# A change to a kernel

A Trainium2 kernel in raw Bass. Each change is traced through the code before it is run; then its result is given, and at the end why.

## The inputs

From the reference program:

~~~python
kernel_name = 'mk_prb_d1_jaxref_r8_9cd6d6'
~~~

The reference program's inputs, by name, type and shape:

~~~text
L0_attn_x: float32 [32, 256, 128]
L0_attn_W_x: float32 [256, 128]
L0_attn_b_x: float32 [256]
L0_attn_W_g: float32 [256, 128]
L0_attn_b_g: float32 [256]
L0_attn_conv_w: float32 [256, 1, 3]
L0_attn_conv_b: float32 [256]
L0_attn_A_raw: float32 [256, 16]
L0_attn_B_ssm: float32 [256, 16]
L0_attn_C_ssm: float32 [256, 16]
L0_attn_W_dt: float32 [256, 128]
L0_attn_b_dt: float32 [256]
L0_attn_W_out: float32 [128, 256]
L0_attn_b_out: float32 [128]
L0_attn_ln_g: float32 [128]
L0_attn_ln_b: float32 [128]
L0_ffn_W1: float32 [8, 128, 512]
L0_ffn_b1: float32 [8, 512]
L0_ffn_W2: float32 [8, 512, 128]
L0_ffn_b2: float32 [8, 128]
~~~

## The kernel

This version passes the check below. Parts that the changes do not touch are left out, as marked.

~~~python
from contextlib import ExitStack
import concourse.bass as bass
from concourse import mybir
ALU = mybir.AluOpType
ACT = mybir.ActivationFunctionType
AX_X = mybir.AxisListType.X
F32 = mybir.dt.float32
F32R = mybir.dt.float32r
BF16 = mybir.dt.bfloat16
I32 = mybir.dt.int32
U32 = mybir.dt.uint32
P = 128
Q = 32
NQ = P // Q
FT = 256
EPS = 1e-5
SOFT = 20.0
DT_MIN, DT_MAX = 0.001, 2.0
ROUND = 12582912.0
def ssm_moe_layer(nc, x, W_x, b_x, W_g, b_g, conv_w, conv_b, A_raw, B_ssm, C_ssm, W_dt, b_dt,
                  W_out, b_out, ln_g, ln_b, W1, b1, W2, b2, out):
    B, L, D = x.shape
    H, S = A_raw.shape
    E, _, DFF = W1.shape
    assert D == P and H % P == 0 and DFF % P == 0 and L % P == 0
    NTOK = B * L
    NT = NTOK // P
    HB = H // P
    KB = DFF // P
    NC = L // Q
    BC = B * NC
    CH = 512
    NCH = NTOK // CH
    TPC = CH // P
    NG = P // NQ
    NPAIR = HB * NG // 2
    PPB = NG // 2
    MAXT = (NTOK + E * (FT - 1)) // FT
    ROWS = (MAXT + 4) * FT
    PIECES = [0, NT // 8, NT // 2, NT]
    QT = len(PIECES) - 1
    NACT = [6, 12, 23]
    XT8 = NT // 8
    GB = 4
    NGATE = B // GB
    FH = FT // P
    CUT = [0, 4, 6, 8, 10, 12, 14, 16]
    NF = len(CUT) - 1
    NYP = 8
    NLOW = 3
    with ExitStack() as ctx:
        def sb(name, shape, dt=F32):
            return ctx.enter_context(nc.sbuf_tensor(name, shape, dt))
        def sem(name):
            return ctx.enter_context(nc.semaphore(name))
        xs_dram = nc.dram_tensor("sorted_tokens", [ROWS, D], F32).ap()
        ys_dram = nc.dram_tensor("sorted_outputs", [ROWS, D], F32).ap()
        xn_dram = nc.dram_tensor("normalised_tokens", [NTOK, D], F32).ap()
        RA = sb("RA", [P, NTOK])
        RB = sb("RB", [P, HB, NTOK])
        RC = sb("RC", [P, HB, NTOK])
        XN = RA[:, :].rearrange("p (t d) -> p t d", d=D)
        UT = [RA[:, :].rearrange("p (g c) -> p g c", g=NG), RC[:, 0, :].rearrange("p (g c) -> p g c", g=NG)]
        YT = [RC[:, 1, :], RA[:, :]]
        INTRA = RB[:, 0, 0:NTOK // 2].rearrange("p (g m) -> p g m", m=2 * Q)
        NGRP = HB * NG
        INJ = RB[:, 1, 0:NGRP * NQ * S].rearrange("p (g m) -> p g m", m=NQ * S)
        READ = RB[:, 1, NGRP * NQ * S:NGRP * NQ * S + NPAIR * P].rearrange("p (r m) -> p r m", m=P)
        RR = sb("RR", [P, 7 * CH], F32R)
        NSLOT = 4
# ... lines 71 to 73 left out
        needr = sb("needr", [1, MAXT + 4], I32)
        xh = [RR[:, s * CH:(s + 1) * CH] for s in range(2)]
        xl = [RR[:, (2 + s) * CH:(3 + s) * CH] for s in range(2)]
        PW = RR[:, 4 * CH:4 * CH + 2 * 3 * HB * P].rearrange("p (v j m) -> p v j m", v=2, m=P)
        W1h = [RR[:, o * DFF:(o + 1) * DFF] for o in (0, 1, 4)]
        W1l = [RR[:, o * DFF:(o + 1) * DFF] for o in (2, 3, 5)]
        XT = sb("XT", [P, 2 * FT], F32R)
        XTX = sb("XTX", [P, 4 * FT])
        XTF, XSIN = XTX[:, 0:2 * FT], XTX[:, 2 * FT:4 * FT]
        NTT = MAXT + 3
        TEXP = 25
        assert TEXP < NTOK // FT
        AR = sb("AR", [P, 11 * CH])
        ZERO = AR[:, 0:2 * CH]
        mb = [AR[:, (2 + s) * CH:(3 + s) * CH] for s in range(2)]
        eb = [AR[:, (4 + s) * CH:(5 + s) * CH] for s in range(2)]
        junk = AR[:, 6 * CH:7 * CH]
        W2S = [AR[:, s * DFF:(s + 1) * DFF].rearrange("p (k d) -> p k d", k=KB) for s in range(3)]
        RAWX = sb("RAWX", [P, DFF])
        W1RAW = [AR[:, 3 * CH:4 * CH], AR[:, 9 * CH:10 * CH], AR[:, 10 * CH:11 * CH], RAWX[:, :]]
        def raw_slot(k):
            return k + 1 if k < 2 else 0 if k % 2 == 0 else 3
        def raw_loads(k):
            return sum(raw_slot(j) == raw_slot(k) for j in range(k + 1))
        HID = [AR[:, (4 + 2 * n) * CH:(6 + 2 * n) * CH].rearrange("p (k t) -> p k t", k=KB) for n in range(2)]
        YSB = AR[:, 8 * CH:9 * CH]
        TG = AR[:, 9 * CH:11 * CH]
        identity = sb("identity", [P, P])
        vrows = sb("vrows", [8 + E * KB, P])
        VC = sb("VC", [P, 8 + E * KB])
# ... lines 104 to 125 left out
        acc1 = sb("acc1", [P, HB, NCH])
        acc2 = sb("acc2", [P, HB, NCH])
        sumx = sb("sumx", [P, NCH])
        sumt = sb("sumt", [P, 1])
        dtv = sb("dtv", [P, HB, 2])
        mean = sb("mean", [P, NT])
        rstd = sb("rstd", [P, NT])
# ... lines 133 to 136 left out
        epst, softc, c15, rnd = (consts[:, n:n + 1] for n in range(4))
        cmask = sb("cmask", [P, B * NC], BF16)
        A32 = sb("A32", [P, NPAIR])
        AP2 = sb("AP2", [P, 2, NPAIR])
        half4 = sb("half4", [P, 2, NQ])
        half = sb("half", [P, 2])
        jv = sb("jv", [P, Q + 1])
        jr = sb("jr", [P, Q])
        VG = (1, 3, 11, 12, 13, 15)
        def scaled(g):
            by_v = sum(v <= g for v in VG)
            return g + 1 - by_v, by_v
        wmean = sb("wmean", [P, HB + 1])
        fs = [[sb(f"fs{n}_{k}", [P, 16]) for n in range(5)] for k in range(3)]
        o = [0]
        def carve(region, n, dt=F32):
            a = region[:, o[0]:o[0] + n]
            o[0] += n
            return a if dt == F32 else a.bitcast(dt)
        RC1 = RC[:, 1, :]
        WRAW = carve(RC1, (3 * HB + HB) * D).rearrange("p (j d) -> p j d", d=D)
        WT = carve(RC1, 3 * HB * P)
        WOP = carve(RC1, HB * P).rearrange("p (b h) -> p b h", b=HB)
        ST = carve(RC1, NT * 6).rearrange("p (t k) -> p t k", k=6)
# ... lines 161 to 163 left out
        OH = carve(RC1, E * NT // 2, BF16)
        PI = carve(RC1, E * NT)
        PA = carve(RC1, E * NT)
        ONE = carve(RC1, E * NT)
        NUL = carve(RC1, P // 2, BF16)
        ONEB = carve(RC1, P // 2, BF16)
# ... lines 170 to 175 left out
        EX = carve(RC1, NS2).rearrange("p (b s j) -> p b s j", b=HB, s=S)
        ER = carve(RC1, HB * S * Q).rearrange("p (b s j) -> p b s j", b=HB, s=S)
        KP = carve(RC1, HB * (2 * Q - 1)).rearrange("p (b j) -> p b j", b=HB)
        TA = carve(RC1, HB * (Q + 1) * Q)
        TB = carve(RC1, HB * (Q + 1) * Q)
        D0 = [AR[:, 0:2 * BC], RAWX[:, :]]
        SX = [AR[:, 2 * (n + 1) * BC:2 * (n + 2) * BC] for n in range(2)]
        NDUO = NPAIR // 2
        DPB = PPB // 2
        TB8 = 8
        NB8 = NT // TB8
        TC = TB8 * D
        def batch(region, k):
            return region[:, k * TC:(k + 1) * TC].rearrange("p (t d) -> p t d", d=D)
        NAR = NB8 // 2
        GA = [batch(AR[:, 3 * CH:], n) for n in range(NAR)] + [batch(RB[:, 0, NTOK // 2:], n) for n in range(NB8 - NAR)]
        TH = NTOK // 4
        VV = [batch(RB[:, 1, o4:], k) for o4 in (0, 2 * TH, TH, 3 * TH) for k in range(2)]
        assert NB8 == 8 and NG * P == NTOK // 2 and NG * NQ * S == NTOK // 4 and PPB * P == NTOK // 4
        PS = ctx.enter_context(nc.psum_tensor("PS", [P, 8, 512], F32))
        ps = [PS[:, n, :] for n in range(8)]
        XB = [batch(RC[:, 1, :], NB8 - NAR + n) for n in range(NAR - 1)] + [batch(XTX[:, :], 0)] + [batch(RB[:, 0, :], n) for n in range(NB8 - NAR)]
        def vpsum(t):
            return ps[(t // 4) % 8][:, (t % 4) * D:(t % 4 + 1) * D]
        def vv(t):
            return VV[t // TB8][:, t % TB8, :]
# ... lines 202 to 232 left out
        s_fily = sem("sorted_outputs_cleared")
# ... lines 234 to 258 left out
        s_asp = sem("a_softplus_input")
        s_asq = sem("a_softplus_done")
        s_earg = sem("exponents_ready")
        s_eexp = sem("decays_ready")
        s_jv = sem("iotas_ready")
        s_mat = sem("matrices_ready")
        s_w1 = [sem(f"w1_loaded_{s}") for s in range(4)]
        s_w2 = [sem(f"w2_loaded_{s}") for s in range(3)]
        s_ws = sem("w1_split")
        s_b2 = sem("b2_pair_ready")
        s_xs = sem("sorted_tile_loaded")
        s_tt = sem("sorted_tile_transposed")
        s_xtr = sem("sorted_tile_in_place")
# ... lines 272 to 299 left out
        ZR = 2 * CH // D
        XSR = ROWS // P
        NZ = -(-XSR // ZR)
        YR = (ROWS - NTOK) // P
        NY = -(-YR // ZR)
# ... lines 305 to 314 left out
        NSMALL = len(small)
        def slot(i):
            return bass.ds((i & 1) * FT, FT)
        def tile_of(region, i):
            return region[:, slot(i)].rearrange("p (h d) -> p h d", h=FH)
        def gate_cols(n):
            return slice(n * GB * L, (n + 1) * GB * L)
        def expert_bounds(eng):
            eng.wait_ge(s_bnd, 1)
            return [0, *nc.values_load_multi_w_load_instructions(tsi[0:1, :], engines=(eng.engine,), min_val=1, max_val=MAXT)[1]]
        block = ctx.enter_context(nc.Block())
        @block.sync
        def _(sp):
# ... lines 328 to 333 left out
            for n in range(NZ):
                w = min(ZR, XSR - n * ZR) * D
                sp.dma_start(xs_z[:, n * ZR * D:n * ZR * D + w], ZERO[:, 0:w]).then_inc(s_fill, 16)
            for n in range(NY):
                w = min(ZR, YR - n * ZR) * D
                sp.dma_start(ys_dram[NTOK:ROWS, :].rearrange("(p r) d -> p (r d)", p=P)[:, n * ZR * D:n * ZR * D + w],
                             ZERO[:, 0:w]).then_inc(s_fily, 16)
            for k in range(2):
                sp.dma_start(W1RAW[raw_slot(k)], W1[k]).then_inc(s_w1[raw_slot(k)], 16)
            sp.wait_ge(s_nrm, QT)
            sp.wait_ge(s_nra, QT)
            def store_xn(c):
                if c >= 2:
                    sp.wait_ge(s_xt[c % 2], c // 2)
                sp.dma_start(xn_v[:, c * TPC:(c + 1) * TPC, :], XN[:, c * TPC:(c + 1) * TPC, :]).then_inc(s_xnd, 16)
            def load_w1(k):
                sp.dma_start(W1RAW[raw_slot(k)], W1[k % E]).then_inc(s_w1[raw_slot(k)], 16)
            def load_w2(k):
                sp.dma_start(W2S[k % 3], W2[k % E].rearrange("(k p) d -> p k d", p=P)).then_inc(s_w2[k % 3], 16)
                sp.dma_start(b2s[:, k % 3, :], b2[k % E:k % E + 1, :].broadcast_to([P, D])).then_inc(s_w2[k % 3], 16)
            for c in range(6):
                store_xn(c)
# ... lines 356 to 361 left out
            def wait_rows(i):
                sp.wait_ge(s_ready, sp.value_load(needr[0:1, i], min_val=1, max_val=NT))
            def load_tile(t):
                for q in range(NQ):
                    part = xs_v[q][t] if isinstance(t, int) else xs_v[q][bass.ds(t, 1)].rearrange("o b k a -> b (o k) a")
                    sp.dma_start(XSIN[Q * q:Q * q + Q, slot(t)].rearrange("p (k a) -> p k a", a=Q), part).then_inc(s_xs, 16)
            wait_rows(slice(0, 1))
            load_tile(0)
            sp.wait_ge(s_fill, 16 * NZ)
            sp.wait_ge(s_fily, 16 * NY)
            for s in range(2):
                load_w2(s)
            wait_rows(slice(1, 2))
            sp.wait_ge(s_xs, 16 * NQ)
            load_tile(1)
            for c in range(12, NCH):
                store_xn(c)
            sp.wait_ge(s_tt, 1)
            wait_rows(slice(2, 3))
            sp.wait_ge(s_xs, 2 * 16 * NQ)
            load_tile(2)
            for hb in range(HB):
# ... lines 384 to 388 left out
            sp.wait_ge(s_tt, 2)
            wait_rows(slice(3, 4))
            sp.wait_ge(s_xs, 3 * 16 * NQ)
            load_tile(3)
            for g in range(E):
# ... lines 394 to 402 left out
                with sp.Fori(bounds[g], bounds[g + 1]) as i:
                    sp.wait_ge(s_xs, i * (16 * NQ) + 4 * 16 * NQ)
                    sp.sem_inc(s_step2, 1)
                    sp.wait_ge(s_tt, i + 3)
                    sp.sem_inc(s_step2, 1)
                    wait_rows(bass.ds(i + 4, 1))
                    sp.sem_inc(s_step2, 1)
                    load_tile(i + 4)
# ... lines 411 to 413 left out
                    sp.sem_inc(s_step2, 1)
                    sp.dma_start(ys_v[bass.ds(i, 1)].rearrange("o p h d -> p (o h) d"), tile_of(YSB, i)).then_inc(s_yst, 16)
            def load_x(n):
                sp.dma_start(XB[n], x_v[:, n * TB8:(n + 1) * TB8, :]).then_inc(s_xg[n], 16)
            def load_xn(n):
                sp.dma_start(VV[n], xn_v[:, n * TB8:(n + 1) * TB8, :]).then_inc(s_xr[n], 16)
            sp.wait_ge(s_xs, bounds[E] * (16 * NQ) + 4 * 16 * NQ)
            sp.sem_inc(s_step2, 1)
            sp.wait_ge(s_tt, bounds[E] + 3)
# ... lines 423 to 451 left out
        def _(pool):
            nc.gpsimd.memset(ZERO, 0.0).then_inc(s_zero, 1)
            nc.gpsimd.iota(jv[:, :], [[1, Q + 1]], base=0, channel_multiplier=0,
                           allow_small_or_imprecise_dtypes=True).then_inc(s_jv, 1)
            nc.gpsimd.iota(jr[:, :], [[-1, Q]], base=Q - 1, channel_multiplier=0,
                           allow_small_or_imprecise_dtypes=True).then_inc(s_jv, 1)
            nc.gpsimd.memset(identity[:, :], 0.0).then_inc(s_const, 1)
            nc.gpsimd.memset(NUL, 0.0).then_inc(s_const, 1)
            nc.gpsimd.memset(cmask[:, :], 1.0).then_inc(s_const, 1)
# ... lines 461 to 488 left out
            def prepare(g):
                pool.wait_ge(s_w2[g % 3], 32 * (g // 3 + 1))
                pool.wait_ge(s_w2[(g + 1) % 3], 32 * ((g + 1) // 3 + 1))
                if g >= 1:
                    pool.wait_ge(s_yad, bounds[g])
                nc.gpsimd.tensor_tensor(b2p[:, :], b2s[:, g % 3, :], b2s[:, (g + 1) % 3, :], ALU.add).then_inc(s_b2, 1)
                pool.wait_ge(s_b2, 3 * g + 1)
                nc.gpsimd.tensor_scalar(b2p[:, :], b2p[:, :], 0.5, 0.0, ALU.mult, ALU.add).then_inc(s_b2, 1)
                pool.wait_ge(s_b2, 3 * g + 2)
                pool.wait_ge(s_small, 16 * NSMALL)
                nc.gpsimd.tensor_tensor(b2p[:, :], b2p[:, :], lnb[:, :], ALU.add).then_inc(s_b2, 1)
                pool.wait_ge(s_b2, 3 * g + 3)
# ... lines 501 to 516 left out
            def low_part(i):
                pool.wait_ge(s_xtr, i + 1)
                nc.gpsimd.tensor_tensor(XT[:, FT:2 * FT], XTF[:, slot(i)], XT[:, 0:FT].bitcast(F32), ALU.subtract
                                        ).then_inc(s_xlo, 1)
# ... lines 521 to 555 left out
        def _(act):
# ... lines 557 to 562 left out
            def quarter(q):
                act.wait_ge(s_lnv, q + 1)
                c = slice(PIECES[q], PIECES[q + 1])
                nc.scalar.activation(lt[5][:, c], lt[1][:, c], ACT.Ln, bias=epst).then_inc(s_act, 1)
                act.wait_ge(s_act, q + 1)
                nc.scalar.activation(rstd[:, c], lt[5][:, c], ACT.Exp, scale=-0.5).then_inc(s_lny, 1)
            def high(s, i):
                act.wait_ge(s_xt[s], i + 1)
                if not isinstance(i, int) or i:
                    act.wait_ge(s_pr[2][HB - 1], i * 2 + (s - 1))
                nc.scalar.activation(xh[s], ps[s], ACT.Copy, accum_out=sumx[:, bass.ds(i * 2 + s, 1)]).then_inc(s_hi[s], 1)
            def normalise(q):
                act.wait_ge(s_nmr, q + 1)
                for t in range(PIECES[q + 1] - NACT[q], PIECES[q + 1]):
                    if t == NT - 12:
                        high(0, 0)
                        high(1, 0)
                    ins = nc.scalar.activation(XN[:, t, :], XN[:, t, :], ACT.Identity, scale=rstd[:, t:t + 1],
                                               bias=nmr[:, t:t + 1])
                ins.then_inc(s_nra, 1)
            def weights():
                act.wait_ge(s_wt, 4 * HB)
                PWH = PW[:, 0, :, :].rearrange("p j m -> p (j m)")
                for b, n in ((0, 4 * P), (1, 2 * P)):
                    w = slice(b * 4 * P, b * 4 * P + n)
                    nc.scalar.activation(WT[:, w], ps[b][:, 0:n], ACT.Copy).then_inc(s_wr, 1)
                    nc.scalar.activation(PWH[:, w], ps[b][:, 0:n], ACT.Copy).then_inc(s_wh, 1)
                nc.scalar.activation(WoT[:, :, :].rearrange("p b d -> p (b d)"), ps[3][:, 2 * P:4 * P], ACT.Copy).then_inc(s_wo, 1)
# ... lines 591 to 598 left out
            def gate_input(c):
                for hb in range(HB):
                    act.wait_ge(s_pr[2][hb], c + 1)
                    nc.scalar.activation(RC[:, hb, bass.ds(c * CH, CH)], ps[6 + hb], ACT.Identity,
                                         bias=bg[:, hb:hb + 1]).then_inc(s_ge[hb], 1)
            def softplus(c, blocks=range(HB)):
                for hb in blocks:
                    act.wait_ge(s_min[hb], c + 1)
                    nc.scalar.activation(eb[hb], mb[hb], ACT.Exp).then_inc(s_exp[hb], 1)
                    act.wait_ge(s_exp[hb], c + 1)
                    nc.scalar.activation(eb[hb], eb[hb], ACT.Ln, bias=1.0, accum_out=acc1[:, hb, bass.ds(c, 1)]
                                         ).then_inc(s_ln[hb], 1)
# ... lines 611 to 630 left out
            def high_weights(k):
                act.wait_ge(s_w1[raw_slot(k)], 16)
                nc.scalar.activation(W1h[k], W1RAW[raw_slot(k)], ACT.Copy).then_inc(s_wsh, 1)
            high_weights(0)
            act.wait_ge(s_tt, 1)
            nc.scalar.activation(XT[:, 0:FT], XTF[:, 0:FT], ACT.Copy).then_inc(s_xtr, 1)
            softplus(NCH - 1)
            act.wait_ge(s_pr[2][HB - 1], NCH)
            high_weights(1)
            gate_input(NCH - 1)
            NPIECE = HB * NGATE
            RCF = RC[:, :, :].rearrange("p b t -> p (b t)")
            def gate_piece(n):
                z = RCF[:, bass.ds(n * (GB * L), GB * L)]
                nc.scalar.activation(z, z, ACT.Tanh, scale=0.5).then_inc(s_sig, 1)
            def place_tile(i):
                act.wait_ge(s_tt, i + 1)
                act.wait_ge(s_xlo, i)
                nc.scalar.activation(XT[:, 0:FT], XTF[:, slot(i)], ACT.Copy).then_inc(s_xtr, 1)
            def hidden(g, i):
                for n in range(2):
                    e = (g + n) % E
                    for k in range(KB):
                        if k % 2 == 0:
                            act.wait_ge(s_m1[n], i * KB + (k + 2))
                        nc.scalar.activation(HID[n][:, k, :], ps[2 * n + k // 2][:, (k % 2) * FT:(k % 2 + 1) * FT],
                                             ACT.Relu, bias=B1C[:, e, k:k + 1]).then_inc(s_re[n], 1)
            def output(i):
                act.wait_ge(s_m2, i + 1)
                act.wait_ge(s_yst, i * 16 + 16)
                for h in range(FH):
                    ins = nc.scalar.activation(YSB[:, bass.ds((i & 1) * FT + h * D, D)], ps[5 + h][:, 0:D], ACT.Copy, scale=0.5)
                ins.then_inc(s_ysb, 1)
# ... lines 664 to 672 left out
            def expert_tile(g, i):
                hidden(g, i)
                place_tile(i + 1)
                if g < 2:
                    with act.If(i < NPIECE):
                        gate_piece(nc.s_assert_within(i, 0, NPIECE - 1, skip_runtime_bounds_check_because="the If"))
                with act.If(i == TEXP):
                    act.wait_ge(s_earg, 1)
                    nc.scalar.activation(EX, EX, ACT.Exp).then_inc(s_eexp, 1)
                    nc.scalar.activation(ER, ER, ACT.Exp).then_inc(s_eexp, 1)
                output(i)
            for g in range(E):
                if g == 2:
                    with act.If(bounds[2] < NPIECE):
                        with act.Fori(bounds[2], NPIECE) as n:
                            gate_piece(n)
                if 1 <= g < E - 1:
# ... lines 690 to 693 left out
                if g == 0:
                    with act.If(bounds[1] > 1):
                        with act.Fori(1, bounds[1]) as i:
                            expert_tile(0, i)
                else:
                    with act.Fori(bounds[g], bounds[g + 1]) as i:
                        expert_tile(g, i)
            def decay(q):
                if q >= 2:
                    act.wait_ge(s_scan, q - 1)
                for k in range(2):
                    r = 2 * q + k
                    nc.scalar.activation(D0[q % 2][:, k * BC:(k + 1) * BC], cmask[:, :], ACT.Identity,
                                         scale=A32[:, r:r + 1]).then_inc(s_d0, 1)
# ... lines 708 to 718 left out
            def scale_groups(k):
                act.wait_ge(s_fr, k + 1)
                for g in range(CUT[k], CUT[k + 1]):
                    if g in VG:
                        continue
                    for t in range(4 * g, 4 * g + 4):
                        j = t - 4 * CUT[k]
                        ins = nc.scalar.activation(vv(t), vpsum(t), ACT.Copy, scale=fs[k % 3][3][:, j:j + 1])
                    ins.then_inc(s_fn, 1)
# ... lines 728 to 745 left out
        def _(dve):
            count = [0]
            def link(ins):
                count[0] += 1
                ins.then_inc(s_dve, 1)
                dve.wait_ge(s_dve, count[0])
            V = nc.vector
# ... lines 753 to 763 left out
            def refine(v, y, a, b_):
                link(V.tensor_tensor(a, y, y, ALU.mult))
                link(V.tensor_tensor(b_, a, v, ALU.mult))
                link(V.tensor_scalar(a, b_, -0.5, 1.5, ALU.mult, ALU.add))
                link(V.tensor_tensor(y, y, a, ALU.mult))
            def variance(st, m, v, t1, t2):
                V.tensor_tensor(m, st[:, :, 1], st[:, :, 4], ALU.add)
                V.tensor_tensor(t1, st[:, :, 1], st[:, :, 4], ALU.subtract)
                link(V.tensor_tensor(v, st[:, :, 2], st[:, :, 5], ALU.add))
                link(V.scalar_tensor_tensor(t2, t1, 0.25, t1, ALU.mult, ALU.mult))
                V.tensor_scalar(m, m, 0.5, None, ALU.mult)
                link(V.scalar_tensor_tensor(t1, v, 1.0 / D, t2, ALU.mult, ALU.add))
# ... lines 776 to 792 left out
            def scales(q):
                c = slice(PIECES[q], PIECES[q + 1])
                link(V.tensor_tensor(xd[:, c, :], XN[:, c, 0:2], mean[:, c].rearrange("p (t o) -> p t o", o=1).broadcast_to(
                    [P, PIECES[q + 1] - PIECES[q], 2]), ALU.subtract))
                dve.wait_ge(s_lny, q + 1)
                y, a, b_ = rstd[:, c], lt[7][:, c], lt[8][:, c]
                link(V.tensor_tensor(a, y, y, ALU.mult))
                link(V.scalar_tensor_tensor(b_, lt[1][:, c], EPS, a, ALU.add, ALU.mult))
                link(V.tensor_scalar(a, b_, -0.5, 1.5, ALU.mult, ALU.add))
                link(V.tensor_tensor(y, y, a, ALU.mult))
                V.scalar_tensor_tensor(nmr[:, c], mean[:, c], -1.0, rstd[:, c], ALU.mult, ALU.mult).then_inc(s_nmr, 1)
# ... lines 804 to 823 left out
            def low(s, i):
                dve.wait_ge(s_hi[s], i + 1)
                V.tensor_tensor(xl[s], ps[s], xh[s].bitcast(F32), ALU.subtract).then_inc(s_lo[s], 1)
# ... lines 827 to 847 left out
            def clamp(c, hb):
                dve.wait_ge(s_pr[0][hb], c + 1)
                if not isinstance(c, int) or c:
                    dve.wait_ge(s_exp[hb], c)
                V.scalar_tensor_tensor(mb[hb], ps[2 + hb], bdt[:, hb:hb + 1], softc.broadcast_to([P, CH]), ALU.add, ALU.min,
                                       accum_out=acc2[:, hb, bass.ds(c, 1)]).then_inc(s_min[hb], 1)
            def split_low(k):
                dve.wait_ge(s_wsh, k + 1)
                V.tensor_tensor(W1l[k % 3], W1RAW[raw_slot(k)], W1h[k % 3].bitcast(F32), ALU.subtract).then_inc(s_ws, 1)
            def low_tile(i):
                dve.wait_ge(s_xtr, i + 1)
                V.tensor_tensor(XT[:, FT:2 * FT], XTF[:, slot(i)], XT[:, 0:FT].bitcast(F32), ALU.subtract
                                ).then_inc(s_xlo, 1)
            done = [0]
            def tiles_to(n):
                for i in range(done[0], min(n, NTT)):
                    dve.wait_ge(s_xs, 16 * NQ * (i + 1))
                    if i >= 2:
                        dve.wait_ge(s_xlo, i - 1)
                        dve.wait_ge(s_tt, i - 1)
                    V.transpose(XTF[:, slot(i)].rearrange("p (k b) -> p k b", b=Q),
                                XSIN[:, slot(i)].rearrange("p (k a) -> p k a", a=Q)).then_inc(s_tt, 1)
                    done[0] = i + 1
            def step(s, i, last=False):
# ... lines 872 to 875 left out
                if last:
                    dve.wait_ge(s_hi[0], NCH // 2)
                    dve.wait_ge(s_hi[1], NCH // 2)
                    V.tensor_reduce(sumt[:, :], sumx[:, :], AX_X, ALU.add).then_inc(s_sumx, 1)
                    split_low(0)
                    low_tile(0)
# ... lines 882 to 911 left out
            for i in range(1, NCH // 2 - 1):
                step(0, i)
                step(1, i)
            tiles_to(2)
            step(0, NCH // 2 - 1)
            step(1, NCH // 2 - 1, last=True)
            split_low(1)
            tiles_to(3)
            for hb in range(HB):
                dve.wait_ge(s_ue[hb], NCH)
            dve.wait_ge(s_ws, 2)
            def ahead(j):
                return (10 * j + 67) // 21
            def split_weights(k):
                dve.wait_ge(s_w1[raw_slot(k)], 16 * raw_loads(k))
                V.tensor_copy(W1h[k % 3], W1RAW[raw_slot(k)]).then_inc(s_wsh, 1)
                split_low(k)
            for hb in range(HB):
                for n in range(NGATE):
                    c = gate_cols(n)
                    u, z = RB[:, hb, c], RC[:, hb, c]
                    u3 = u.rearrange("p (b l) -> p b l", l=L)
                    t3 = TG.rearrange("p (b l) -> p b l", l=L)
# ... lines 935 to 950 left out
                    link(V.tensor_tensor(z, u, TG, ALU.add))
                    tiles_to(ahead(third + 2) if third else 5)
                    if hb == 0 and n == 0:
                        dve.wait_ge(s_ready, NT)
# ... lines 955 to 958 left out
                    link(V.transpose(UT[hb][:, :, n * w:(n + 1) * w].rearrange("p g c -> p c g"),
                                     z.rearrange("p (c i) -> p c i", i=Q)))
                    tiles_to(ahead(third + 3))
            for hb in range(HB):
                dve.wait_ge(s_min[hb], NCH)
                dve.wait_ge(s_ln[hb], NCH)
            dve.wait_ge(s_sumr, 1)
            V.tensor_reduce(dtv[:, :, 0], acc1[:, :, :], AX_X, ALU.add)
            link(V.tensor_reduce(dtv[:, :, 1], acc2[:, :, :], AX_X, ALU.add))
            link(V.tensor_tensor(dtv[:, :, 1], bdtm[:, :], dtv[:, :, 1], ALU.subtract))
            link(V.tensor_tensor(dtv[:, :, 0], dtv[:, :, 0], dtv[:, :, 1], ALU.add))
            link(V.tensor_scalar(dtv[:, :, 0], dtv[:, :, 0], 1.0 / NTOK, DT_MIN, ALU.mult, ALU.max))
            link(V.tensor_scalar(dtv[:, :, 0], dtv[:, :, 0], DT_MAX, None, ALU.min))
            dve.wait_ge(s_asq, 2)
            link(V.tensor_tensor(Aneg[:, :, :], sv[:, :, :], sv2[:, :, :], ALU.add))
            link(V.tensor_scalar(Aneg[:, :, :], Aneg[:, :, :], -1.0, None, ALU.mult))
            for hb in range(HB):
                link(V.tensor_scalar(aval[:, hb, :], Aneg[:, hb, :], dtv[:, hb, 0:1], None, ALU.mult))
            dve.wait_ge(s_jv, 2)
            av = aval[:, :, :].rearrange("p b (s o) -> p b s o", o=1)
            for hb in range(HB):
                V.tensor_tensor(EX[:, hb], av[:, hb].broadcast_to([P, S, Q + 1]),
                                jv[:, :].rearrange("p (o j) -> p o j", o=1).broadcast_to([P, S, Q + 1]), ALU.mult)
                ins = V.tensor_tensor(ER[:, hb], av[:, hb].broadcast_to([P, S, Q]),
                                      jr[:, :].rearrange("p (o j) -> p o j", o=1).broadcast_to([P, S, Q]), ALU.mult)
            ins.then_inc(s_earg, 1)
            tiles_to(27)
            for n in range(3 * NTOK // 2 // CH):
                hb, c = (0, n * CH) if n < NCH // 2 else (1, n * CH - NTOK // 2)
                V.memset(RB[:, hb, c:c + CH], 0.0)
                if n in (11, 23):
                    tiles_to(28 + n // 12)
            V.memset(KP.rearrange("p b j -> p (b j)"), 0.0)
            dve.wait_ge(s_const, 6)
            dve.wait_ge(s_wo, 1)
            V.tensor_reduce(wmean[:, 0:HB], WoT[:, :, :], AX_X, ALU.add)
            link(V.tensor_reduce(wmean[:, HB:HB + 1], bo[:, :], AX_X, ALU.add))
            for b in range(HB):
                V.scalar_tensor_tensor(WoT[:, b, :], wmean[:, b:b + 1].broadcast_to([P, D]), -1.0 / D, WoT[:, b, :],
                                       ALU.mult, ALU.add)
            link(V.scalar_tensor_tensor(bo[:, :], wmean[:, HB:HB + 1].broadcast_to([P, D]), -1.0 / D, bo[:, :],
                                        ALU.mult, ALU.add))
            link(V.tensor_copy(bop[:, :], bo[:, :]))
            link(V.tensor_tensor(bor[:, :], bo[:, :], bop[:, :], ALU.subtract))
            V.tensor_copy(bop[Q:2 * Q, :], bor[Q:2 * Q, :])
            link(V.tensor_copy(bop[2 * Q:, :], bor[2 * Q:, :]))
            link(V.tensor_tensor(bor[2 * Q:, :], bor[2 * Q:, :], bop[2 * Q:, :], ALU.subtract))
            link(V.tensor_copy(bop[2 * Q:, :], bor[2 * Q:, :]))
            link(V.tensor_reduce(half4[:, :, :], identity[:, :].rearrange("p (q h s) -> p h q s", q=NQ, h=2), AX_X, ALU.add))
            link(V.tensor_reduce(half[:, :], half4[:, :, :], AX_X, ALU.add))
            tiles_to(30)
            dve.wait_ge(s_eexp, 1)
            V.tensor_scalar(sv[:, :, :], EX[:, :, :, 1], -1.0, None, ALU.add)
            link(V.tensor_scalar(sv2[:, :, :], Aneg[:, :, :], 1e-6, None, ALU.add))
            link(V.reciprocal(sv2[:, :, :], sv2[:, :, :]))
            link(V.tensor_tensor(sv[:, :, :], sv[:, :, :], sv2[:, :, :], ALU.mult))
            link(V.tensor_tensor(sv[:, :, :], sv[:, :, :], Bssm[:, :, :], ALU.mult))
            link(V.tensor_tensor(sv2[:, :, :], sv[:, :, :], Cssm[:, :, :], ALU.mult))
            KT = TA[:, 0:HB * Q * S].rearrange("p (b j s) -> p b j s", b=HB, s=S)
            for hb in range(HB):
                ins = V.tensor_tensor(KT[:, hb], EX[:, hb, :, 0:Q].rearrange("p s j -> p j s"),
                                      sv2[:, hb, :].rearrange("p (o s) -> p o s", o=1).broadcast_to([P, Q, S]), ALU.mult)
            link(ins)
            for hb in range(HB):
                ins = V.tensor_reduce(KP[:, hb, Q - 1:2 * Q - 1], KT[:, hb], AX_X, ALU.add)
            link(ins)
            TO = TA[:, 0:HB * Q * Q].rearrange("p (b i j) -> p b i j", b=HB, j=Q)
            TT = TB[:, 0:HB * Q * Q].rearrange("p (b g i) -> p b g i", b=HB, i=Q)
            tiles_to(31)
            for j in range(Q):
                ins = V.tensor_copy(TO[:, :, :, j], KP[:, :, Q - 1 - j:2 * Q - 1 - j])
            link(ins)
            tiles_to(32)
            link(V.transpose(TB[:, 0:HB * Q * Q].rearrange("p (b g i) -> p b i g", b=HB, i=Q), TO))
            IN5 = INTRA.rearrange("p (b g) (w i) -> p b g w i", b=HB, i=Q)
            for q in range(NQ):
                r = slice(Q * q, Q * q + Q)
                for hb in range(HB):
                    ins = V.tensor_copy(IN5[r, hb, :, q % 2, :], TT[r, hb])
                if q % 2:
                    tiles_to(32 + q // 2)
            link(ins)
            IE = TA[:, 0:HB * S * Q].rearrange("p (b s j) -> p b s j", b=HB, s=S)
            IT = TB[:, 0:HB * S * Q].rearrange("p (b g s) -> p b g s", b=HB, s=S)
            dve.wait_ge(s_eexp, 2)
            for hb in range(HB):
                ins = V.tensor_tensor(IE[:, hb], ER[:, hb],
                                      sv[:, hb, :].rearrange("p (s o) -> p s o", o=1).broadcast_to([P, S, Q]), ALU.mult)
            link(ins)
            link(V.transpose(TB[:, 0:HB * S * Q].rearrange("p (b g s) -> p b s g", b=HB, s=S), IE))
            INJ5 = INJ.rearrange("p (b g) (q s) -> p b g q s", b=HB, q=NQ)
            for q in range(NQ):
                r = slice(Q * q, Q * q + Q)
                for hb in range(HB):
                    ins = V.tensor_copy(INJ5[r, hb, :, q, :], IT[r, hb])
            link(ins)
            tiles_to(34)
            RD = TA.rearrange("p (b i x) -> p b i x", b=HB, x=Q)
            for hb in range(HB):
                for rep in range(Q // S):
                    V.tensor_tensor(RD[:, hb, 0:Q, rep * S:(rep + 1) * S],
                                    EX[:, hb, :, 1:Q + 1].rearrange("p s j -> p j s"),
                                    Cssm[:, hb, :].rearrange("p (o s) -> p o s", o=1).broadcast_to([P, Q, S]), ALU.mult)
                    ins = V.tensor_copy(RD[:, hb, Q, rep * S:(rep + 1) * S], EX[:, hb, :, Q])
            link(ins)
            tiles_to(35)
            for hb in range(HB):
                ins = V.transpose(TB.rearrange("p (b g i) -> p b i g", b=HB, i=Q + 1)[:, hb],
                                  RD[:, hb])
            link(ins)
            RT = TB.rearrange("p (r a i) -> p a r i", a=2, i=Q + 1)
            for ab in range(2):
                for q in range(NQ):
                    src = slice(Q * q, Q * (q + 1))
                    dst = slice(Q * (2 * (q // 2) + ab), Q * (2 * (q // 2) + ab + 1))
                    m = Q * (2 * ab + q % 2)
                    V.tensor_scalar(READ[dst, :, m:m + Q], RT[src, ab, :, 0:Q], half[src, q % 2:q % 2 + 1], None, ALU.mult)
                    ins = V.tensor_scalar(AP2[dst, q % 2, :], RT[src, ab, :, Q], half[src, q % 2:q % 2 + 1], None, ALU.mult)
                if ab == 0:
                    tiles_to(36)
            link(ins)
            link(V.tensor_tensor(A32[:, :], AP2[:, 0, :], AP2[:, 1, :], ALU.add))
            bounds = expert_bounds(dve)
            tiles_to(MAXT)
            dve.wait_ge(s_re[0], bounds[E] * KB)
            for n in range(2):
# ... lines 1085 to 1087 left out
            def y_piece(hb, n):
                if n == 0:
                    dve.wait_ge(s_yev, (hb + 1) * PPB)
                if hb == 0 and NB8 - NAR <= n < NB8 - 1:
                    dve.wait_ge(s_xb, n - (NB8 - NAR) + 1)
                w = BC // NYP
                V.transpose(YT[hb][:, n * w * Q:(n + 1) * w * Q].rearrange("p (c i) -> p c i", i=Q),
                            UT[hb][:, :, n * w:(n + 1) * w].rearrange("p g c -> p c g")).then_inc(s_ytr, 1)
            def add_x(n):
                dve.wait_ge(s_gat[n], 16 * TB8)
                dve.wait_ge(s_xg[n], 16)
                V.tensor_tensor(GA[n], GA[n], XB[n], ALU.add).then_inc(s_xb, 1)
            XQ = (DPB - 3, DPB + 1, DPB + 4)
# ... lines 1101 to 1116 left out
            def scale_batch(k):
                w = 4 * (CUT[k + 1] - CUT[k])
                sq, a, _, y, b_ = (f[:, 0:w] for f in fs[k % 3])
                dve.wait_ge(s_fy, k + 1)
                link(V.tensor_tensor(a, y, y, ALU.mult))
                link(V.scalar_tensor_tensor(b_, sq, EPS * D, a, ALU.add, ALU.mult))
                link(V.scalar_tensor_tensor(a, b_, -0.5 / D, c15.broadcast_to([P, w]), ALU.mult, ALU.add))
                V.tensor_tensor(y, y, a, ALU.mult).then_inc(s_fr, 1)
            def scale_gain(g):
                k = max(j for j in range(NF) if CUT[j] <= g)
                dve.wait_ge(s_fr, k + 1)
                for t in range(4 * g, 4 * g + 4):
                    j = t - 4 * CUT[k]
                    ins = V.scalar_tensor_tensor(vv(t), vpsum(t), fs[k % 3][3][:, j:j + 1], lng[:, :], ALU.mult, ALU.mult)
                ins.then_inc(s_fp, 1)
            def by_scalar(n):
                return [g for g in (2 * n, 2 * n + 1) if g not in VG]
            def gain(n):
                w = 4 * len(by_scalar(n))
                dve.wait_ge(s_fn, scaled(by_scalar(n)[-1])[0])
                part = VV[n][:, 0:w, :]
                V.tensor_tensor(part, part, lng[:, :].rearrange("p (o d) -> p o d", o=1).broadcast_to([P, w, D]), ALU.mult
                                ).then_inc(s_fg, 1)
            def add_base(n):
                dve.wait_ge(s_fg, sum(len(by_scalar(m)) > 0 for m in range(n + 1)))
                dve.wait_ge(s_fp, scaled(2 * n + 1)[1])
                dve.wait_ge(s_xb, n + 1)
                V.tensor_tensor(VV[n], VV[n], GA[n], ALU.add).then_inc(s_fo, 1)
# ... lines 1145 to 1192 left out
        def _(pe):
            T = nc.tensor
            pe.wait_ge(s_const, 6)
            pe.wait_ge(s_wraw, 64)
            for n in range(4 * HB):
# ... lines 1198 to 1200 left out
                src = WRAW[:, n, :] if n < 3 * HB else WOP[:, n - 3 * HB, :]
                T.transpose(ps[bank][:, (n % 4) * P:(n % 4 + 1) * P], src, identity[:, :]).then_inc(s_wt, 1)
            pe.wait_ge(s_small, 16 * NSMALL)
            R = 8 + E * KB
            T.transpose(ps[2][:, 0:R], vrows[:, :], identity[0:R, 0:R]).then_inc(s_vt, 1)
            def transpose_chunk(s, i):
                t0 = (i * 2 + s) * TPC
                q = sum(t0 >= b for b in PIECES[1:])
                pe.wait_ge(s_nrm, q + 1)
                pe.wait_ge(s_nra, q + 1)
                if i:
                    pe.wait_ge(s_lo[s], i)
                for t in range(TPC):
                    ins = T.transpose(ps[s][:, t * P:(t + 1) * P], XN[:, t0 + t, :], identity[:, :])
                ins.then_inc(s_xt[s], 1)
# ... lines 1216 to 1221 left out
            def project(s, i, parts=range(3)):
                c = i * 2 + s
                pe.wait_ge(s_lo[s], i + 1)
                for j in parts:
                    free = (s_min, s_ue, s_ge)[j]
                    for hb in range(HB):
                        if not isinstance(c, int) or c:
                            pe.wait_ge(free[hb], c)
                        n, bank = j * HB + hb, ps[2 + 2 * j + hb]
                        T.matmul(bank, PW[:, 0, n, :], xh[s], start=True, stop=False)
                        T.matmul(bank, PW[:, 0, n, :], xl[s], start=False, stop=False)
                        T.matmul(bank, PW[:, 1, n, :], xh[s], start=False, stop=True).then_inc(s_pr[j][hb], 1)
# ... lines 1234 to 1260 left out
            for g in range(E):
# ... lines 1262 to 1265 left out
                with pe.Fori(bounds[g], bounds[g + 1]) as i:
                    pe.wait_ge(s_xlo, i + 1)
                    for n in range(2):
# ... lines 1269 to 1273 left out
                        for k in range(KB):
# ... lines 1275 to 1277 left out
                            T.matmul(bank, W1h[slot][:, w], XT[:, FT:2 * FT], start=False, stop=False)
                            T.matmul(bank, W1l[slot][:, w], XT[:, 0:FT], start=False, stop=True).then_inc(s_m1[n], 1)
                    if g == 0:
                        pe.wait_ge(s_ue[1], NCH)
# ... lines 1282 to 1308 left out
            def out_bank(r, w):
                return ps[2 + 2 * (r % 3) + w][:, 0:BC]
# ... lines 1311 to 1336 left out
            def first_half(n):
                pe.wait_ge(s_ytr, n * NYP // (NT // 4) + 1)
                pe.wait_ge(s_xr[n // 2], 16)
                if n >= 8:
                    pe.wait_ge(s_fn, scaled(n - 8)[0])
                    pe.wait_ge(s_fp, scaled(n - 8)[1])
                T.matmul(ps[n % 8].rearrange("p (t d) -> p t d", d=D), first[:, :],
                         bop[:, :].rearrange("p (o d) -> p o d", o=1).broadcast_to([P, 4, D]), start=True, stop=False)
                T.matmul(ps[n % 8], identity[:, :], VV[n // 2][:, 4 * (n % 2):4 * (n % 2) + 4, :].rearrange("p t d -> p (t d)"),
                         start=False, stop=False)
                for t in range(4 * n, 4 * n + 4):
                    T.matmul(vpsum(t), YT[0][:, t * P:(t + 1) * P], WoT[:, 0, :], start=False, stop=False)
            def second_half(n):
                pe.wait_ge(s_ytr, NYP + n * NYP // (NT // 4) + 1)
                for t in range(4 * n, 4 * n + 4):
                    ins = T.matmul(vpsum(t), YT[1][:, t * P:(t + 1) * P], WoT[:, 1, :], start=False, stop=(t % 4 == 3))
                ins.then_inc(s_po, 1)
# ... lines 1354 to 1360 left out
_INS = ['x', 'W_x', 'b_x', 'W_g', 'b_g', 'conv_w', 'conv_b', 'A_raw', 'B_ssm', 'C_ssm', 'W_dt', 'b_dt', 'W_out', 'b_out',
        'ln_g', 'ln_b']
_INS = ['L0_attn_' + n for n in _INS] + ['L0_ffn_' + n for n in ('W1', 'b1', 'W2', 'b2')]
_OUTS = [((32, 256, 128), 'float32')]
def kernel(**inputs):
# ... lines 1366 to 1371 left out
    for name in _INS:
        a = _np.ascontiguousarray(inputs[name])
        arrays[f"in_{name}_dram"] = a
        args.append(nc.dram_tensor(f"in_{name}_dram", a.shape, _mybir.dt.from_np(a.dtype), kind="ExternalInput").ap())
    for i, (shape, dtype) in enumerate(_OUTS):
        dt = _mybir.dt.from_np(_np.dtype(dtype))
        args.append(nc.dram_tensor(f"out_{i}_dram", shape, dt, kind="ExternalOutput").ap())
# ... lines 1379 to 1383 left out
~~~

## The check

Each version is built for the chip and then run in the instruction-level simulator with its race detector on. The run must end, and the outputs must be finite and agree with the reference within bounds. A version can fail by a data race, a semaphore race, a deadlock, NaN or inf, wrong values, a read of memory that it has not written, or a refusal by the build. The simulator fills memory that was never written with NaN and refuses most reads of bytes that still belong to an earlier tile.

## Change 1, to the kernel above

~~~diff
--- before.py
+++ after.py
@@ -55,6 +55,7 @@
             return ctx.enter_context(nc.semaphore(name))
         xs_dram = nc.dram_tensor("sorted_tokens", [ROWS, D], F32).ap()
         ys_dram = nc.dram_tensor("sorted_outputs", [ROWS, D], F32).ap()
+        zero_dram = nc.dram_tensor("zero_row", [1, NTOK // 2], F32).ap()
         xn_dram = nc.dram_tensor("normalised_tokens", [NTOK, D], F32).ap()
         RA = sb("RA", [P, NTOK])
         RB = sb("RB", [P, HB, NTOK])
@@ -81,8 +82,9 @@
         XTX = sb("XTX", [P, 4 * FT])
         XTF, XSIN = XTX[:, 0:2 * FT], XTX[:, 2 * FT:4 * FT]
         NTT = MAXT + 3
-        TEXP = 25
-        assert TEXP < NTOK // FT
+        TEXP = 28
+        TZERO = 29
+        assert TEXP < TZERO < NTOK // FT
         AR = sb("AR", [P, 11 * CH])
         ZERO = AR[:, 0:2 * CH]
         mb = [AR[:, (2 + s) * CH:(3 + s) * CH] for s in range(2)]
@@ -140,6 +142,8 @@
         AP2 = sb("AP2", [P, 2, NPAIR])
         half4 = sb("half4", [P, 2, NQ])
         half = sb("half", [P, 2])
+        quad = sb("quad", [P, NQ])
+        odd = sb("odd", [P, 2])
         jv = sb("jv", [P, Q + 1])
         jr = sb("jr", [P, Q])
         VG = (1, 3, 11, 12, 13, 15)
@@ -262,6 +266,9 @@
         s_eexp = sem("decays_ready")
         s_jv = sem("iotas_ready")
         s_mat = sem("matrices_ready")
+        s_zrow = sem("zero_row_stored")
+        s_gdone = sem("gates_done")
+        s_rzero = sem("reading_matrix_cleared")
         s_w1 = [sem(f"w1_loaded_{s}") for s in range(4)]
         s_w2 = [sem(f"w2_loaded_{s}") for s in range(3)]
         s_ws = sem("w1_split")
@@ -338,6 +345,7 @@
                 w = min(ZR, YR - n * ZR) * D
                 sp.dma_start(ys_dram[NTOK:ROWS, :].rearrange("(p r) d -> p (r d)", p=P)[:, n * ZR * D:n * ZR * D + w],
                              ZERO[:, 0:w]).then_inc(s_fily, 16)
+            sp.dma_start(zero_dram.rearrange("o (r c) -> (o r) c", c=2 * CH), ZERO[0:NTOK // (4 * CH), :]).then_inc(s_zrow, 16)
             for k in range(2):
                 sp.dma_start(W1RAW[raw_slot(k)], W1[k]).then_inc(s_w1[raw_slot(k)], 16)
             sp.wait_ge(s_nrm, QT)
@@ -680,6 +688,10 @@
                     act.wait_ge(s_earg, 1)
                     nc.scalar.activation(EX, EX, ACT.Exp).then_inc(s_eexp, 1)
                     nc.scalar.activation(ER, ER, ACT.Exp).then_inc(s_eexp, 1)
+                with act.If(i == TZERO):
+                    act.wait_ge(s_gdone, 1)
+                    act.wait_ge(s_zrow, 16)
+                    act.dma_start(RB[:, 1, NTOK // 2:NTOK], zero_dram.broadcast_to([P, NTOK // 2])).then_inc(s_rzero, 16)
                 output(i)
             for g in range(E):
                 if g == 2:
@@ -921,7 +933,7 @@
                 dve.wait_ge(s_ue[hb], NCH)
             dve.wait_ge(s_ws, 2)
             def ahead(j):
-                return (10 * j + 67) // 21
+                return (10 * j + 64) // 20
             def split_weights(k):
                 dve.wait_ge(s_w1[raw_slot(k)], 16 * raw_loads(k))
                 V.tensor_copy(W1h[k % 3], W1RAW[raw_slot(k)]).then_inc(s_wsh, 1)
@@ -963,7 +975,7 @@
                 dve.wait_ge(s_min[hb], NCH)
                 dve.wait_ge(s_ln[hb], NCH)
             dve.wait_ge(s_sumr, 1)
-            V.tensor_reduce(dtv[:, :, 0], acc1[:, :, :], AX_X, ALU.add)
+            V.tensor_reduce(dtv[:, :, 0], acc1[:, :, :], AX_X, ALU.add).then_inc(s_gdone, 1)
             link(V.tensor_reduce(dtv[:, :, 1], acc2[:, :, :], AX_X, ALU.add))
             link(V.tensor_tensor(dtv[:, :, 1], bdtm[:, :], dtv[:, :, 1], ALU.subtract))
             link(V.tensor_tensor(dtv[:, :, 0], dtv[:, :, 0], dtv[:, :, 1], ALU.add))
@@ -982,12 +994,7 @@
                 ins = V.tensor_tensor(ER[:, hb], av[:, hb].broadcast_to([P, S, Q]),
                                       jr[:, :].rearrange("p (o j) -> p o j", o=1).broadcast_to([P, S, Q]), ALU.mult)
             ins.then_inc(s_earg, 1)
-            tiles_to(27)
-            for n in range(3 * NTOK // 2 // CH):
-                hb, c = (0, n * CH) if n < NCH // 2 else (1, n * CH - NTOK // 2)
-                V.memset(RB[:, hb, c:c + CH], 0.0)
-                if n in (11, 23):
-                    tiles_to(28 + n // 12)
+            tiles_to(28)
             V.memset(KP.rearrange("p b j -> p (b j)"), 0.0)
             dve.wait_ge(s_const, 6)
             dve.wait_ge(s_wo, 1)
@@ -1006,7 +1013,9 @@
             link(V.tensor_copy(bop[2 * Q:, :], bor[2 * Q:, :]))
             link(V.tensor_reduce(half4[:, :, :], identity[:, :].rearrange("p (q h s) -> p h q s", q=NQ, h=2), AX_X, ALU.add))
             link(V.tensor_reduce(half[:, :], half4[:, :, :], AX_X, ALU.add))
-            tiles_to(30)
+            link(V.tensor_reduce(quad[:, :], identity[:, :].rearrange("p (q i) -> p q i", q=NQ), AX_X, ALU.add))
+            link(V.tensor_tensor(odd[:, :], quad[:, 0:2], quad[:, 2:4], ALU.add))
+            tiles_to(29)
             dve.wait_ge(s_eexp, 1)
             V.tensor_scalar(sv[:, :, :], EX[:, :, :, 1], -1.0, None, ALU.add)
             link(V.tensor_scalar(sv2[:, :, :], Aneg[:, :, :], 1e-6, None, ALU.add))
@@ -1024,20 +1033,15 @@
             link(ins)
             TO = TA[:, 0:HB * Q * Q].rearrange("p (b i j) -> p b i j", b=HB, j=Q)
             TT = TB[:, 0:HB * Q * Q].rearrange("p (b g i) -> p b g i", b=HB, i=Q)
+            tiles_to(30)
+            lag0 = KP[:, :, Q - 1:Q]
+            link(V.tensor_copy(TO, bass.AP(lag0.tensor, lag0.offset, [lag0.ap[0], lag0.ap[1], (1, Q), (-1, Q)])))
+            link(V.transpose(TB[:, 0:HB * Q * Q].rearrange("p (b g i) -> p b i g", b=HB, i=Q), TO))
             tiles_to(31)
-            for j in range(Q):
-                ins = V.tensor_copy(TO[:, :, :, j], KP[:, :, Q - 1 - j:2 * Q - 1 - j])
-            link(ins)
-            tiles_to(32)
-            link(V.transpose(TB[:, 0:HB * Q * Q].rearrange("p (b g i) -> p b i g", b=HB, i=Q), TO))
             IN5 = INTRA.rearrange("p (b g) (w i) -> p b g w i", b=HB, i=Q)
-            for q in range(NQ):
-                r = slice(Q * q, Q * q + Q)
+            for w in range(2):
                 for hb in range(HB):
-                    ins = V.tensor_copy(IN5[r, hb, :, q % 2, :], TT[r, hb])
-                if q % 2:
-                    tiles_to(32 + q // 2)
-            link(ins)
+                    V.tensor_scalar(IN5[:, hb, :, w, :], TT[:, hb], odd[:, w:w + 1], None, ALU.mult)
             IE = TA[:, 0:HB * S * Q].rearrange("p (b s j) -> p b s j", b=HB, s=S)
             IT = TB[:, 0:HB * S * Q].rearrange("p (b g s) -> p b g s", b=HB, s=S)
             dve.wait_ge(s_eexp, 2)
@@ -1045,14 +1049,15 @@
                 ins = V.tensor_tensor(IE[:, hb], ER[:, hb],
                                       sv[:, hb, :].rearrange("p (s o) -> p s o", o=1).broadcast_to([P, S, Q]), ALU.mult)
             link(ins)
-            link(V.transpose(TB[:, 0:HB * S * Q].rearrange("p (b g s) -> p b s g", b=HB, s=S), IE))
+            tiles_to(32)
+            link(V.transpose(IT.rearrange("p b g s -> p b s g"), IE))
             INJ5 = INJ.rearrange("p (b g) (q s) -> p b g q s", b=HB, q=NQ)
             for q in range(NQ):
-                r = slice(Q * q, Q * q + Q)
                 for hb in range(HB):
-                    ins = V.tensor_copy(INJ5[r, hb, :, q, :], IT[r, hb])
+                    ins = V.tensor_scalar(INJ5[:, hb, :, q, :], IT[:, hb], quad[:, q:q + 1], None, ALU.mult)
+                if q == 1:
+                    tiles_to(33)
             link(ins)
-            tiles_to(34)
             RD = TA.rearrange("p (b i x) -> p b i x", b=HB, x=Q)
             for hb in range(HB):
                 for rep in range(Q // S):
@@ -1061,11 +1066,13 @@
                                     Cssm[:, hb, :].rearrange("p (o s) -> p o s", o=1).broadcast_to([P, Q, S]), ALU.mult)
                     ins = V.tensor_copy(RD[:, hb, Q, rep * S:(rep + 1) * S], EX[:, hb, :, Q])
             link(ins)
-            tiles_to(35)
+            tiles_to(34)
             for hb in range(HB):
                 ins = V.transpose(TB.rearrange("p (b g i) -> p b i g", b=HB, i=Q + 1)[:, hb],
                                   RD[:, hb])
             link(ins)
+            tiles_to(35)
+            dve.wait_ge(s_rzero, 16)
             RT = TB.rearrange("p (r a i) -> p a r i", a=2, i=Q + 1)
             for ab in range(2):
                 for q in range(NQ):
~~~

### Trace

1. Diff inventory.
 - New DRAM `zero_dram` [1, 4096], one row.
 - `TEXP` 25 to 28, new `TZERO` 29; both index ACT's expert tiles.
 - New SBUF `quad` [P,4], `odd` [P,2]; new semaphores `s_zrow`, `s_gdone`, `s_rzero`.
 - SP: a DMA from `ZERO[0:4, :]` to `zero_dram`, incrementing `s_zrow`.
 - ACT `expert_tile`: at i==29 a broadcast DMA into `RB[:, 1, 4096:8192]`, incrementing `s_rzero`.
 - DVE: `ahead` constants; `s_gdone` on the `acc1` reduce; 24 memsets of RB removed; the `tiles_to` counts from 27 to 35 moved.
 - DVE: `quad`/`odd` built; Toeplitz copy through a hand-built AP; INTRA and INJ written with masks over all partitions; `s_rzero` wait before READ.

2. Sizes. B=32, L=256, D=128 give NTOK=8192, NT=64, NCH=16, BC=256. Q=32 gives NG=32. The assert `NG * NQ * S == NTOK // 4` gives S=16. HB*D scaling `NG // 2 * P` = 2048 holds, and H=256 gives HB=2, NPAIR=32. INTRA is `RB[:,0,0:4096]`, INJ `RB[:,1,0:4096]`, READ `RB[:,1,4096:8192]`. HID needs KB*FT = 1024, so KB=4, DFF=512. `ZERO[0:4, :]` is 4 x 1024 = 4096 elements, equal to the row. The shapes of the new DMAs match.

3. Does removing the memsets leave unwritten bytes? The old code cleared INTRA, INJ and READ (8 + 16 chunks of 512). Now `IN5[:, hb, :, w, :]` for w 0..1, hb 0..1 covers every column of INTRA on all partitions; `INJ5[:, hb, :, q, :]` for q 0..3 does the same for INJ. READ is exactly the DMA's target. Coverage is complete.

4. Are the masks right? `quad[p,q]` sums the identity's 32 columns of quadrant q: 1 when p lies in quadrant q, else 0. `odd[:,0]` = quad0+quad2 and `odd[:,1]` = quad1+quad3, matching the old `q % 2` placement. Both producers are linked, and the identity was already read under `s_const` 6. Values agree with the removed partial copies.

5. The hand-built AP: base `KP[:, :, 31]`, dims b (step 63, count 2), i (+1, 32), j (-1, 32). It reads 31+i-j, in 0..62. The old loop had `TO[.., i, j] = KP[.., 31-j+i]`. Same elements, the partition step comes from dim 0, and no later step leaves the row. Legal and equal.

6. Missing link after the IN5 writes: four `V.tensor_scalar` read TT in TB. The next writer of TB is the transpose into IT, which follows `link(ins)` on IE. The Trainium skill says VectorE is strict FIFO, and that wait sits on a later DVE instruction. IE writes TA, whose last reader, the transpose of TO, was linked. No hazard is visible there.

7. RB against the ACT DMA: `s_gdone` rides on the `acc1` reduce, after the last gate piece. The reads of u in `link(V.tensor_tensor(z, u, TG, ALU.add))` are waited for earlier. `act.wait_ge(s_zrow, 16)` covers the read of `zero_dram`. `dve.wait_ge(s_rzero, 16)` precedes the READ writes, so RAW and WAW close.

8. Who next writes the bytes of ZERO? `W2S[0]` = `AR[:, 0:512]`, `W2S[1]` = `AR[:, 512:1024]`. SP runs `sp.wait_ge(s_fill, 16 * NZ)`, `sp.wait_ge(s_fily, 16 * NY)`, then `load_w2(s)`. Those waits cover the older readers of ZERO; the new reader increments only `s_zrow`, which only ACT waits for, at tile 29. The Trainium skill states that nothing orders DMAs across the 16 engines and that one queue is no substitute for the completion semaphore. The 4-partition source spreads over 4 engines, while the W2 load uses 16. This write-after-read is unordered by any printed wait, although much time passes between the two. It is a real exposure; whether the detector counts it depends on how it treats one issuing queue.

9. Slot dependences of `tiles_to`. Transposing tile i needs `s_xlo` >= i-1, so tile i-2 placed, which happens in `expert_tile(i-3)`. SP's `load_tile(i + 4)` needs `s_tt` >= i+3. For DVE before `s_earg`: `tiles_to(28)` comes after it, and the gates reach `ahead(third + 3)`. `third` is set in a left-out line; with 16 pieces of three steps its top value would be 45, giving (480+64)//20 = 27, consistent with the `tiles_to(28)` that follows. Passing 29 there would take an argument of at least 54. The old top was 547//21 = 26, followed by `tiles_to(27)`, the same pattern.

10. Can ACT reach the exponentials at TEXP=28? `expert_tile(28)` runs `hidden(28)`, then `place_tile(29)`, and only then `with act.If(i == TEXP)`. `place_tile(29)` begins with `act.wait_ge(s_tt, i + 1)`, so `s_tt` >= 30. Each DVE tile transpose adds one, so 30 requires tile index 29, reached by `tiles_to(30)`.
 DVE now issues `tiles_to(29)` (indices up to 28, `s_tt` = 29) and immediately `dve.wait_ge(s_eexp, 1)`. The next `tiles_to(30)` stands after the sv, KT and KP work, all behind that wait. `s_eexp` is incremented only inside the `If`, behind `place_tile(29)`.
 ACT waits for `s_tt` 30; DVE waits for `s_eexp` 1. Neither moves.

11. Test of the counting against the earlier version: TEXP=25 needed `place_tile(26)`, `s_tt` >= 27, while DVE had already run `tiles_to(30)` before waiting for `s_eexp`. That closed with three tiles to spare. Prologue check: tile 0 is placed on `act.wait_ge(s_tt, 1)`, one increment per tile. Tile 27 placed in `expert_tile(26)` needs 28, and tile 28 needs 29, both available. So the stop comes exactly at tile 29's placement. NTT exceeds 32, so `min(n, NTT)` does not change the counts.

12. Other waits: at TZERO=29 ACT would need `s_gdone`, already given. `s_rzero` is waited for after `tiles_to(35)`, whose tile 34 needs `expert_tile(31)`, later than 29. This pair would close by itself, but it is never reached.

13. Weighing: the cycle in step 10 is certain on every schedule, independent of data except that tiles 28 and 29 exist, which at least 32 tiles guarantee. The ZERO overwrite of step 8 happens earlier in time but rests on the detector treating DMAs of one queue as unordered. The forecast is a hang with ACT at `place_tile(29)` and DVE at `s_eexp`; a reported data race on ZERO is the second possibility.

Verdict before the run: it deadlocks (chance of passing: 3 in 100).

### Result

The version failed with a data race.

~~~text
RaceCondition: Single-core race (core 0)
WRITE(AR) without proper synchronization with prior op READ(AR) that updates zero_row_stored to 16, but this WRITE only waited on zero_row_stored >= 0. Both are SDMA packets (numbered per (queue, engine) ring, over the whole run, in the order their producers registered them): prior is packets on HWDGE queue of SP (qSPDynamicHW) engines 0,1,2,3 (#34 on engine 0); current is packets on HWDGE queue of SP (qSPDynamicHW) engines 0,1,2,3,4,5,6,7,8,9,10,11,12,13,14,15 (#54 on engine 0): the two DMAs spray these bytes over their engines differently (or the simulator does not know which engine moves wh [cut]
Prior Instruction I-88 :  SP DMACopy out=[dt.float32@zero_row_set:[[1024, 4], [1, 1024]]] in=[dt.float32@AR_set:[[5632, 4], [1, 1024]]] queue=qSPDynamicHW mode=Copy oob_is_err=True cce_op=AluOpType.bypass single_packet=False ant_dge_precooked=True  update:S[zero_row_stored]+=16
Current Instruction I-208 :  SP DMACopy wait:S[sorted_outputs_cleared]>=48 out=[dt.float32@AR_set:[[5632, 128], [128, 4], [1, 128]]] in=[dt.float32@in_L0_ffn_W2_dram_set:[[128, 128], [16384, 4], [1, 128]]] queue=qSPDynamicHW mode=Copy oob_is_err=True cce_op=AluOpType.bypass single_packet=False ant_dge_precooked=True  update:S[w2_loaded_0]+=16
  F
~~~

## Trying a fix

Step 8 found it: I-88 reads `ZERO[0:4, :]` in AR on engines 0-3, updating `zero_row_stored` to 16; I-208, `load_w2(0)`, overwrites AR on engines 0-15, waiting only for `sorted_outputs_cleared` >= 48. SP needs `s_zrow` at 16. Step 10's cycle also needs `tiles_to(30)`.

~~~diff
--- before.py
+++ after.py
@@ -378,4 +378,5 @@
             sp.wait_ge(s_fill, 16 * NZ)
             sp.wait_ge(s_fily, 16 * NY)
+            sp.wait_ge(s_zrow, 16)
             for s in range(2):
                 load_w2(s)
@@ -1016,5 +1017,5 @@
             link(V.tensor_reduce(quad[:, :], identity[:, :].rearrange("p (q i) -> p q i", q=NQ), AX_X, ALU.add))
             link(V.tensor_tensor(odd[:, :], quad[:, 0:2], quad[:, 2:4], ALU.add))
-            tiles_to(29)
+            tiles_to(30)
             dve.wait_ge(s_eexp, 1)
             V.tensor_scalar(sv[:, :, :], EX[:, :, :, 1], -1.0, None, ALU.add)
~~~

The SP wait orders both W2 loads into the ZERO bytes after I-88's read. With `tiles_to(30)`, `s_tt` reaches 30 before DVE waits for `s_eexp`, so `place_tile(29)` can pass; tile 29 itself needs only `s_xlo` >= 28, supplied by `expert_tile(26)` and its low part. The later `tiles_to(30)` adds nothing. The remaining risk is the changed `ahead` against left-out weight splits, or another race after the one that stopped the run. Chance of passing: 82 in 100.

The patched version passed the check.

The passing run confirms the two edits together: the wait on `s_zrow` and the larger tile count. It does not show the hang, and it does not test `tiles_to(30)` alone; the patched version was not run on a chip. The `s_zrow` wait cures the race and gives up only the overlap of the zero-row store with what SP issues next. The forecast's "itself needs only `s_xlo` >= 28" is false: tile 29 also waits for `s_xs` >= 1920 and `s_tt` >= 28.

## Why change 1 failed

The Trainium skill's DMA page decides it: nothing orders DMAs across the 16 engines, even from one queue, so where another engine overwrites the bytes, the write must be ordered after the reader's completion, by a wait on its semaphore or by a wait that implies it. Within one queue of one engine, a later write does come after an earlier read. Before the change, SP's waits on `s_fill` and `s_fily` covered the DMAs that read `ZERO`. The new DMA increments only `s_zrow`, and SP does not wait for it before `load_w2(s)`.

The second fault is a cycle: a wait must not stand before the increments that its own producer needs.

On a chip the same order is missing. If the write overtook the read, W2 values would enter the zero row and then `RB[:, 1, NTOK // 2:NTOK]`. The long gap between the DMAs makes that unlikely, but guarantees nothing (not run).

The trace in hindsight. Step 8 found the exact pair and the missing wait, but left open whether the detector counts it, which it said "depends on how it treats one issuing queue". Its own facts, 4 engines against 16, with the rule it cited, already closed that question. Step 13 then ranked the race second. It noted that the overwrite comes earlier, yet preferred the certain hang. `load_w2(s)` stands before `load_tile(1)`, while the hang needs tile 29, so the detector meets the race first.

The hang of step 10 recounts correctly on the printed lines, given that `ahead(...)` stays below 30; that rests on `third`, which a left-out line sets. No run shows the hang, since the race stopped the failing one.

To carry over. When a change adds a DMA that reads a buffer later reused, check that the next writer is ordered after that DMA's completion, by a wait on its semaphore or by a wait that implies it. If both DMAs come from one queue but spread the shared bytes over their engines differently, treat a missing wait as a race, and rank it by when it is reached.
